# A change to a kernel

A Trainium2 kernel in raw Bass. Each change is traced through the code before it is run; then its result is given, and at the end why.

## The inputs

The reference program's inputs, by name, type and shape:

~~~text
L0_attn_x: float32 [2, 512, 256]
L0_attn_Wq: float32 [256, 256]
L0_attn_bq: float32 [256]
L0_attn_Wk: float32 [256, 256]
L0_attn_bk: float32 [256]
L0_attn_Wv: float32 [256, 256]
L0_attn_bv: float32 [256]
L0_ffn_gate_w: float32 [64, 256]
L0_ffn_w_gate_up: float32 [64, 352, 256]
L0_ffn_w_down: float32 [64, 256, 176]
L0_ffn_ws_gate_up: float32 [704, 256]
L0_ffn_ws_down: float32 [256, 352]
~~~

## The kernel

This version passes the check below. Parts that the changes do not touch are left out, as marked.

~~~python
from contextlib import ExitStack
import concourse.bass as bass
from concourse import mybir
P = 128
T, H = 1024, 256
NC = T // P
E, TOPK, F = 64, 6, 176
FS = 352
HEADS, D = 8, 32
HG = P // D
NG = H // P
SEQ_CHUNKS = 4
D16 = E // 2
ROW = H + E + D16
EXTRA = 1
TILES = E + EXTRA
RING = 16
TILE_BITS = 7
F1 = P
F2 = F - F1
W1C = 2 * 2 * F + H
Y_BUFS = 30
SCATTER_LAG = 3
SCATTER_SKIPPED = (1, 4, 7)
KS_SLOT = 2
BIG = 3.0e38
UNCHOSEN = 4096.0
SKIP = 8192
PAIRS = NC // 2
C32 = {}
_at = 0
for _n, _w in (("ident", P), ("dest_first", 1), ("mask8", 8), ("iota_e", E), ("iota_s", P), ("gc", NG), ("kscale", HEADS), ("qscale", NG * P), ("decay", HEADS * P)):
    C32[_n] = (_at, _at + _w)
    _at += _w
C32W = _at
C32_LATE = C32["gc"][0]
C32_FIRST = C32["mask8"][0]
AHEAD = 8
FIRST_LOADS = 12
WARM_UP = 14
PACE = 3
LOOP_PACE = 2
# ... lines 43 to 48 left out
def build(nc, x, wq, wkv, bq, bkv, gate, sgu, sdn, w1, w2, c32, c16, out):
    f32, f16, i32, i16 = mybir.dt.float32, mybir.dt.float16, mybir.dt.int32, mybir.dt.int16
    ALU = mybir.AluOpType
    ACT = mybir.ActivationFunctionType
    AX = mybir.AxisListType.X
    table = nc.dram_tensor("table", [T, ROW], f32, kind="Internal").ap()
    parts = nc.dram_tensor("parts", [T * TOPK, H], f32, kind="Internal").ap()
    with ExitStack() as ctx:
        def sb(name, shape, dt=f32):
            return ctx.enter_context(nc.sbuf_tensor(name, shape, dt))
        def sem(name):
            return ctx.enter_context(nc.semaphore(name))
        k32 = sb("k32", [P, C32W])
        k16 = sb("k16", [P, C16W], f16)
        def c_32(n):
            return k32[:, C32[n][0]:C32[n][1]]
        def c_16(n):
            return k16[:, C16[n][0]:C16[n][1]]
        ident = c_32("ident")
        def slab(name, words):
            return sb(name, [P, words])
        def view(s, at, *dims, dt=f32):
            n = 1
            for d in dims:
                n *= d
            v = s[:, at:at + n * mybir.dt.size(dt) // 4]
            if dt != f32:
                v = v.bitcast(dt)
            names = "abcd"[:len(dims)]
            return v.rearrange(f"p ({' '.join(names)}) -> p {' '.join(names)}", **dict(zip(names, dims)))
        tab_slab = slab("tab_slab", NC * ROW)
        tab = view(tab_slab, 0, NC, ROW)
        tab16 = view(tab_slab, 0, NC, 2 * ROW, dt=i16)
        x_again = view(tab_slab, 0, NC, H)
        x_slab = slab("x_slab", NC * H)
        x_sb = view(x_slab, 0, NC, H)
        qT = view(x_slab, 0, NG, T)
        xnT = sb("xnT", [P, NG, T])
        stats = sb("stats", [P, NC, 6])
        mv = sb("mv", [P, NC, 2])
        rs = sb("rs", [P, 4, NC])
        gate_sb = sb("gate_sb", [P, NG, E])
        early_w = slab("early_w", 3 * NG * H)
        wq_sb = view(early_w, 0, NG, H)
        wkv_sb = view(early_w, NG * H, NG, 2 * H)
        bq_sb = sb("bq_sb", [P, NG])
        bkv_sb = sb("bkv_sb", [P, 2 * H])
        sdn_sb = sb("sdn_sb", [P, 3, H])
        LG = NC * (E + 2)
        NE = NC * E
        route = slab("route", 2 * LG + 2 * NE)
        lg = view(route, 0, NC, E + 2)
        lgm = view(route, LG, NC, E + 2)
        ex = view(route, 2 * LG, NC, E)
        exm = view(route, 2 * LG + NE, NC, E)
        rank_i = sb("rank_i", [P, NE], i32)
        digits = slab("digits", AHEAD * ROW)
        lo_i = view(digits, 0, NE, dt=i32)
        hi_i = view(digits, NE, NE, dt=i32)
        lo_h = view(digits, 2 * NE, NE, dt=f16)
        hi_h = view(digits, 2 * NE + NE // 2, NE, dt=f16)
        ov_sel = view(route, NE, NC, E)
        dest = view(route, 0, NE)
# ... lines 112 to 140 left out
        with nc.sbuf_tensor("w1_ring", [P, RING * W1C], f32) as ring:
            w1_sb = view(ring, 0, RING, W1C)
        with nc.sbuf_tensor("first_slots", [P, FIRST_LOADS * W1C], f32), \
                nc.sbuf_tensor("xn_hi", [P, NG, T], f32) as xn_hi, nc.sbuf_tensor("xn_lo0", [P, T], f32) as xn_lo0:
            pass
        qsT = sb("qsT", [P, NG, T])
        kT = sb("kT", [P, NG, T])
        sact_hi, sact_lo = sb("sact_hi", [P, 3, T]), sb("sact_lo", [P, 3, T])
        sdn_hi = sb("sdn_hi", [P, 3, H])
        pT = sb("pT", [P, 4, HG * P])
        end_of_ring = slab("end_of_ring", RING * W1C - 2 * NG * T - 6 * T - 3 * H - 4 * HG * P)
        with nc.sbuf_tensor("first_w2_slots", [P, FIRST_LOADS * H], f32), \
                nc.sbuf_tensor("wkv_lo", [P, NG, 2 * H], f32) as wkv_lo:
            pass
        w2_slab = slab("w2_slab", RING * H)
        w2_sb = view(w2_slab, 0, RING, H)
        ks = view(w2_slab, KS_SLOT * H, NC, H)
        stmp = view(w2_slab, (KS_SLOT + NC) * H, 2, 512)
        o_slots = (0, 1, KS_SLOT + NC + 4, KS_SLOT + NC + 5, *range(KS_SLOT + NC, KS_SLOT + NC + 4))
        o_parts = [w2_slab[:, n * H:(n + 1) * H] for n in o_slots]
        gcol = sb("gcol", [P, AHEAD], i32)
        rows = view(digits, 0, AHEAD, ROW)
        rows16 = view(digits, 0, AHEAD, 2 * ROW, dt=i16)
        xT_both = sb("xT_both", [P, 4, H])
        xT, xT_lo = xT_both[:, 0:2, :], xT_both[:, 2:4, :]
        wkv_hi = xT_both.rearrange("p (k a) h -> p k (a h)", k=NG)
        sdn_lo = xT_both[:, 0:3, :]
        sg = sb("sg", [P, 2, F])
        act_slab = slab("act_slab", 8 * P)
        act = view(act_slab, 0, 2, 2 * P)
        aT = view(act_slab, 4 * P, 2, 2 * P)
        total = view(act_slab, 0, 2, H)
        with nc.sbuf_tensor("xn_lo1", [P, T], f32) as xn_lo1:
            xn_lo = (xn_lo0, xn_lo1)
        product_slab = slab("product_slab", 4 * H)
        sprod = view(product_slab, 0, 2, 2 * H)
        kv = sb("kv", [P, NC, 2 * H])
        with nc.sbuf_tensor("one_hots", [P, 24 * NE // 2], f32) as hots:
            lo_hot = view(hots, 0, NC * 8, 16, 8, dt=f16)
            hi_hot = view(hots, 16 * NE // 2, 8, NC, E, dt=f16)
        w_split = slab("w_split", 6 * 4 * F)
        w_hi = view(w_split, 0, 4, 4 * F)
        w_lo = view(w_split, 4 * 4 * F, 2, 4 * F)
        part_sb = [view(slab_, at, 2, TOPK // 2, H)
                   for slab_, at in ((early_w, 0), (w_split, 0), (w_split, TOPK * H), (digits, 0))]
        sgu_sb = sb("sgu_sb", [P, NG, 2 * FS])
        end_of_hots = slab("end_of_hots", 3 * H)
        def blocks(s, first, count):
            return [s[:, first + n * H:first + (n + 1) * H] for n in range(count)]
        y_bufs = blocks(early_w, 0, 5) + blocks(product_slab, 0, 4) + blocks(route, 0, 2)
        y_bufs += blocks(route, 6 * H, 2) + blocks(early_w, 5 * H, 1) + blocks(route, 2 * H, 2)
        y_bufs += blocks(tab_slab, 0, NC * ROW // H) + blocks(end_of_hots, 0, 3)
        assert len(y_bufs) == Y_BUFS
        Y_PRODUCTS, Y_STATES, Y_SELECT = range(5, 9), (9, 10, 14, 15), (14, 15)
        banks = ctx.enter_context(nc.psum_tensor("ps", [P, 8, 512], f32))
        ps = [banks[:, b, :] for b in range(8)]
        pair_in = [sem(f"pair_in{q}") for q in range(PAIRS)]
        ident_in = sem("ident_in")
        c16_in = sem("c16_in")
        c32_in = sem("c32_in")
        gate_in = sem("gate_in")
        wq_in = sem("wq_in")
        wkv_in = sem("wkv_in")
# ... lines 204 to 227 left out
        gu_ps, sg_sb, act_sb = sem("gu_ps"), sem("sg_sb"), sem("act_sb")
        aT_ps, aT_sb = sem("aT_ps"), sem("aT_sb")
        y_ps, y_sb = sem("y_ps"), sem("y_sb")
        y_out = [sem(f"y_out{b}") for b in range(Y_BUFS)]
        dest_ready = sem("dest_ready")
        scol_ready, ov_dest_ready = sem("scol_ready"), sem("ov_dest_ready")
        parts_added = [sem(f"parts_added{q}") for q in range(PAIRS)]
        w2_zero = sem("w2_zero")
        ov_hot_ready, ov_list_ps, ov_idx_ready, ov_expert_ready = (
            sem("ov_hot_ready"), sem("ov_list_ps"), sem("ov_idx_ready"), sem("ov_expert_ready"))
        ov_rows_in, ov_w_in = sem("ov_rows_in"), sem("ov_w_in")
        x_again_in = sem("x_again_in")
        sgu_ps, stmp_sb = sem("sgu_ps"), sem("stmp_sb")
        kvb_ready, qs_ready, ks_ready = sem("kvb_ready"), sem("qs_ready"), sem("ks_ready")
        prod_sb, shi_sb, slo_sb = sem("prod_sb"), sem("shi_sb"), sem("slo_sb")
        sdn_hi_ready, sdn_lo_ready = sem("sdn_hi_ready"), sem("sdn_lo_ready")
        kT_ps, kT_sb = sem("kT_ps"), sem("kT_sb")
        s_ps, p_sb = sem("s_ps"), sem("p_sb")
        o_ps, st_ps, st_sb = sem("o_ps"), sem("st_ps"), sem("st_sb")
        total_ready, x_sum, res_sb, last_sb = sem("total_ready"), sem("x_sum"), sem("res_sb"), sem("last_sb")
        o_sb, state_zero = sem("o_sb"), sem("state_zero")
        st_sum = sem("st_sum")
        out_done = sem("out_done")
        waited = sem("waited")
        x_v = x.rearrange("(c p) h -> p c h", p=P)
        out_v = out.rearrange("(c p) h -> p c h", p=P)
        parts_v = parts.rearrange("(p c k) h -> p c k h", c=NC, k=TOPK)
        table_v = table.rearrange("(c p) h -> p c h", p=P)
        def rr(ap):
            return ap.bitcast(mybir.dt.float32r)
        def bc(ap, shape):
            return ap.unsqueeze(2).to_broadcast(shape)
        ov_steps = sem("ov_steps")
        LO_POOL = 3
        LISTED = (4,)
        def y_stores(b):
            return 16 * len(range(b, TILES, Y_BUFS))
        block = ctx.enter_context(nc.Block())
        @block.sync
        def _(sp):
            for n in range(4):
                sp.dma_start(x_sb[:, 2 * n:2 * n + 2, :], x_v[:, 2 * n:2 * n + 2, :]).then_inc(pair_in[n], 16)
            sp.dma_start(k32[:, 0:C32_FIRST], c32[:, 0:C32_FIRST]).then_inc(ident_in, 16)
            sp.dma_start(gate_sb[:], gate).then_inc(gate_in, 16)
            sp.dma_start(wq_sb[:], wq).then_inc(wq_in, 16)
            sp.dma_start(bq_sb[:], bq).then_inc(bias_in, 16)
            sp.dma_start(bkv_sb[:], bkv.partition_broadcast(P)).then_inc(bias_in, 16)
            sp.dma_start(k16[:], c16).then_inc(c16_in, 16)
            sp.dma_start(wkv_sb[:], wkv).then_inc(wkv_in, 16)
            sp.dma_start(k32[:, C32_FIRST:C32_LATE], c32[:, C32_FIRST:C32_LATE]).then_inc(c32_in, 16)
            def load_expert(slot, e):
                sp.dma_start(w1_sb[:, slot, :], w1[e, :, :]).then_inc(w_in[slot], 16)
                sp.dma_start(w2_sb[0:F2, slot, :], w2[e, :, :]).then_inc(w_in[slot], 16)
# ... lines 281 to 288 left out
            def slot_free(t):
                sp.wait_ge(y_ps, t + 1)
                sp.sem_inc(waited, 1)
            with sp.Fori(0, E // RING - 1) as i:
                for s in range(RING):
                    slot_free(i * RING + s)
                    sp.wait_ge(w_in[(s - LOOP_PACE) % RING], i * 32 + (64 if s >= LOOP_PACE else 32))
                    e = i * RING + (RING + s)
                    sp.dma_start(w1_sb[:, s, :], w1[bass.ds(e, 1), :, :].rearrange("a p c -> p (a c)"))\
# ... lines 298 to 327 left out
                    sp.dma_start(w1_sb[:, 0, :], w1[bass.ds(e, 1), :, :].rearrange("a p c -> p (a c)"))\
                        .then_inc(ov_w_in, 16)
                    sp.dma_start(w2_sb[0:F2, 0, :], w2[bass.ds(e, 1), :, :].rearrange("a p c -> p (a c)"))\
                        .then_inc(ov_w_in, 16)
            sp.wait_ge(y_ps, n_ov + TILES)
            sp.sem_inc(waited, 1)
            sp.wait_ge(y_out[0], n_ov * 16 + y_stores(0))
            sp.sem_inc(waited, 1)
            for b in range(1, Y_BUFS):
                sp.wait_ge(y_out[b], y_stores(b))
            for q in range(PAIRS):
                sp.dma_start(part_sb[q], parts_v[:, 2 * q:2 * q + 2, 0:TOPK // 2, :]).then_inc(pair_in[q], 16)
            for n in range(2):
                sp.dma_start(x_again[:, 4 * n:4 * n + 4, :], x_v[:, 4 * n:4 * n + 4, :]).then_inc(x_again_in, 16)
            for c in range(NC):
                if c < NC - 1:
                    sp.wait_ge(res_sb, c + 1)
                else:
                    sp.wait_ge(last_sb, 1)
                sp.dma_start(out_v[:, c, :], x_again[:, c, :]).then_inc(out_done, 16)
            sp.wait_ge(out_done, 16 * NC)
        @block.gpsimd
        def _(pool):
            nc.gpsimd.memset(zero[:], 0.0).then_inc(zero_ready, 1)
            nc.gpsimd.memset(silu_try[:], 0.0).then_inc(zero_ready, 1)
            nc.gpsimd.memset(w2_slab[:, 0:FIRST_LOADS * H], 0.0).then_inc(w2_zero, 1)
            nc.gpsimd.memset(act[:], 0.0).then_inc(zero_ready, 1)
            pool.wait_ge(xn_ready, NC)
            pool.dma_start(table_v[:, :, 0:H], tab[:, :, 0:H]).then_inc(table_out, 16)
            G = nc.gpsimd
# ... lines 358 to 373 left out
            pool.wait_ge(columns_ready, 2)
            pool.dma_start(table_v[:, :, H:ROW], tab[:, :, H:ROW]).then_inc(table_out, 16)
            pool.wait_ge(hot_ready, 2)
            nc.gpsimd.memset(rows[:], 0.0).then_inc(zero_ready, 1)
            pool.wait_ge(zero_ready, 4)
            pool.wait_ge(table_out, 32)
            def gather(r):
                pool.indirect_dma_start(
                    out=rows[:, r, :], out_offset=None, in_=table,
                    in_offset=bass.IndirectOffsetOnAxis(ap=gcol[:, r:r + 1], axis=0),
                    bounds_check=T - 1, oob_is_err=False).then_inc(rows_in[r], 16)
            pool.wait_ge(gcol_ready, 1)
            for r in range(AHEAD):
                gather(r)
            def fetch(t, k):
                pool.wait_ge(gcol_ready, t + 2)
                gather(k % AHEAD)
            def scatter(t):
                pool.wait_ge(scol_ready, t + 1)
                pool.wait_ge(y_sb, t + 1)
                pool.indirect_dma_start(
                    out=parts, out_offset=bass.IndirectOffsetOnAxis(ap=scol[:, t:t + 1], axis=0),
                    in_=y_bufs[t % Y_BUFS], in_offset=None, bounds_check=T * TOPK - 1,
                    oob_is_err=False).then_inc(y_out[t % Y_BUFS], 16)
            scattered = 0
            for t in range(TILES - AHEAD):
# ... lines 400 to 407 left out
            with pool.If(n_ov > 0):
                with pool.Fori(0, n_ov) as j:
                    pool.wait_ge(ov_idx_ready, j + 1)
                    pool.sem_inc(waited, 1)
                    pool.indirect_dma_start(
                        out=rows[:, 0, :], out_offset=None, in_=table,
                        in_offset=bass.IndirectOffsetOnAxis(ap=ov_idx[:, 0:1], axis=0),
                        bounds_check=T - 1, oob_is_err=False).then_inc(ov_rows_in, 16)
                    pool.wait_ge(y_sb, j + (TILES + 1))
                    pool.wait_ge(ov_dest_ready, j + 1)
                    pool.sem_inc(waited, 1)
                    pool.indirect_dma_start(
                        out=parts, out_offset=bass.IndirectOffsetOnAxis(ap=ov_idx[:, 1:2], axis=0),
                        in_=y_bufs[0], in_offset=None, bounds_check=T * TOPK - 1,
                        oob_is_err=False).then_inc(y_out[0], 16)
            for q in range(PAIRS):
                pool.wait_ge(pair_in[q], 32)
                pool.dma_start(part_sb[q], parts_v[:, 2 * q:2 * q + 2, TOPK // 2:TOPK, :], accum_op=ALU.add)\
                    .then_inc(parts_added[q], 16)
            for c in range(NC - 1):
                pool.wait_ge(o_sb, c + 1)
                pool.wait_ge(x_sum, c // 2 + 1)
                G.tensor_tensor(x_again[:, c, :], o_parts[c], x_again[:, c, :], ALU.add).then_inc(res_sb, 1)
        @block.scalar
        def _(act_e):
            act_e.wait_ge(var_ready, 1)
            nc.scalar.activation(rs[:, 1, :], rs[:, 0, :], ACT.Sqrt).then_inc(std_ready, 1)
            for n in range(2):
                act_e.wait_ge(xnT_ps, n + 1)
# ... lines 437 to 464 left out
            def split_w(i, k):
                t = i * RING + k
                act_e.wait_ge(w_in[k % RING], i * 32 + 32 * (k // RING + 1))
                if not (isinstance(t, int) and t < 4):
                    act_e.wait_ge(gu_ps, t - 3)
                nc.scalar.copy(rr(w_hi[:, k % 4, :]), w1_sb[:, k % RING, 0:4 * F]).then_inc(whi_sb, 1)
            def evac_xT(t, k):
                act_e.wait_ge(xT_ps, t + 1)
                if not (isinstance(t, int) and t < 2):
                    act_e.wait_ge(gu_ps, t - 1)
                nc.scalar.copy(rr(xT[:, k % 2, :]), ps[k % 2][:, 0:H]).then_inc(xT_sb, 1)
            def silu(t, k):
                act_e.wait_ge(gu_ps, t + 1)
                if not (isinstance(t, int) and t < 2):
                    act_e.wait_ge(act_sb, t - 1)
                nc.scalar.activation(sg[:, k % 2, :], ps[2 + k % 2][:, 0:F], ACT.Silu).then_inc(sg_sb, 1)
            def evac_aT(t, k):
                act_e.wait_ge(aT_ps, t + 1)
                if not (isinstance(t, int) and t < 2):
                    act_e.wait_ge(y_ps, t - 1)
                nc.scalar.copy(aT[:, k % 2, :], ps[4 + k % 2][:, 0:2 * P]).then_inc(aT_sb, 1)
            def evac_y(t):
                act_e.wait_ge(y_ps, t + 1)
                if t >= Y_BUFS:
                    act_e.wait_ge(y_out[t % Y_BUFS], 16 * (t // Y_BUFS))
                nc.scalar.copy(y_bufs[t % Y_BUFS], ps[6 + t % 2][:, 0:H]).then_inc(y_sb, 1)
            for c in range(NC):
                act_e.wait_ge(kv_ps, c + 1)
# ... lines 493 to 501 left out
            def expert_act(i, k, ahead=3):
                t = i * RING + k
                if not (isinstance(t, int) and t < 2):
                    evac_y(t - 2)
                if ahead >= 3:
                    split_w(i, k + 3)
                if ahead >= 1:
                    silu(t + 1, k + 1)
                if ahead >= 2:
                    evac_xT(t + 2, k)
                evac_aT(t, k)
# ... lines 513 to 518 left out
            with act_e.If(n_ov > 0):
                with act_e.Fori(0, n_ov) as j:
# ... lines 521 to 529 left out
                    act_e.wait_ge(y_out[0], j * 16 + y_stores(0))
                    nc.scalar.copy(y_bufs[0], ps[6][:, 0:H]).then_inc(y_sb, 1)
            act_e.wait_ge(y_ps, n_ov + TILES)
            act_e.wait_ge(kvb_ready, NC)
            act_e.wait_ge(shared_in, 96)
            def scale_k(h, chunks):
                nc.scalar.activation(ks[:, chunks, h * D:(h + 1) * D], kv[:, chunks, h * D:(h + 1) * D], ACT.Identity,
                                     scale=c_32("kscale")[:, h:h + 1]).then_inc(ks_ready, 1)
# ... lines 538 to 540 left out
            def high_product(n):
                rows_n = P if n % 3 < 2 else last
                act_e.wait_ge(prod_sb, n + 1)
                nc.scalar.copy(rr(sact_hi[0:rows_n, n % 3, (n // 3) * 512:(n // 3 + 1) * 512]),
                               sprod[0:rows_n, n % 2, :]).then_inc(shi_sb, 1)
# ... lines 546 to 563 left out
            def evac_state(c, g):
                m = c % SEQ_CHUNKS
                act_e.wait_ge(st_ps, NG * (c - c // SEQ_CHUNKS) + g + 1)
                if c >= SEQ_CHUNKS:
                    act_e.wait_ge(st_sum, NG * max(m, 1))
                    if m == 0:
                        act_e.wait_ge(o_ps, 2 * 2)
                for h in range(HG):
                    rows_h, cols_h = slice(h * D, (h + 1) * D), slice(h * D, (h + 1) * D)
                    dst = state[rows_h, 0, g, cols_h] if m == 0 else st_new[rows_h, m - 1, g, cols_h]
                    ins = nc.scalar.copy(dst, ps[6 + g][rows_h, cols_h])
                ins.then_inc(st_sb, 1)
            def evac_o(c):
                act_e.wait_ge(o_ps, 2 * (c + 1))
                nc.scalar.copy(o_parts[c], ps[4 + c % 2][:, 0:H]).then_inc(o_sb, 1)
            act_e.wait_ge(state_zero, 2)
            act_e.wait_ge(prod_sb, 6)
# ... lines 581 to 588 left out
        def _(dve):
            step = [0]
            def link(ins):
                step[0] += 1
                ins.then_inc(dve_step, 1)
                dve.wait_ge(dve_step, step[0])
            V = nc.vector
            for c in range(NC):
                if c % 2 == 0:
                    dve.wait_ge(pair_in[c // 2], 16)
                ins = V.bn_stats(stats[:, c, :], x_sb[:, c, :])
            link(ins)
            for c in range(NC):
                ins = V.bn_aggr(mv[:, c, :], stats[:, c, :])
            link(ins)
            V.tensor_scalar(rs[:, 0, :], mv[:, :, 1], 1e-5, None, ALU.add).then_inc(var_ready, 1)
            dve.wait_ge(std_ready, 1)
            link(V.reciprocal(rs[:, 2, :], rs[:, 1, :]))
# ... lines 607 to 624 left out
            link(V.tensor_scalar(neg_max[:], top8[:, :, 0], -1.0, None, ALU.mult))
            V.memset(top8[:, :, TOPK:8], BIG).then_inc(shifted_ready, 1)
            dve.wait_ge(shifted_ready, 1)
            for c in range(NC):
# ... lines 629 to 634 left out
            flat = chosen[:].rearrange("p c e -> p (c e)")
            V.tensor_tensor_scan(dest, flat, flat, c_32("dest_first"), ALU.add, ALU.max).then_inc(dest_ready, 1)
            dve.wait_ge(rank_ps, 1)
            link(V.scalar_tensor_tensor(rank_i[:], chosen[:].rearrange("p c e -> p (c e)"), -UNCHOSEN, ps[5][:],
# ... lines 639 to 663 left out
            def indices(lst, tmp, g_out):
                link(V.tensor_scalar(tmp, lst, 0.0, float(SKIP + 1), ALU.is_equal, ALU.mult))
                return V.scalar_tensor_tensor(g_out, lst, -1.0, tmp, ALU.add, ALU.add)
            link(indices(ps[4][:, 0:E], pad[:, 0:E], gidx[:, 0:E]))
            V.tensor_copy(gcol[:], gidx[:, 0:AHEAD]).then_inc(gcol_ready, 1)
            V.tensor_copy(rank_f[:], rank_i[:])
            dve.wait_ge(rank_ps, 2)
# ... lines 671 to 673 left out
            link(V.tensor_tensor_scan(ov[:, 1, :], ov_ones[:], ov[:, 0, :], 0.0, ALU.mult, ALU.add))
            V.tensor_scalar(ov_n[:], ov[0:1, 1, E - 1:E], float(-EXTRA), 0.0, ALU.add, ALU.max).then_inc(ov_ready, 1)
            V.tensor_tensor(ov[:, 2, :], ov[:, 1, :], ov[:, 0, :], ALU.subtract).then_inc(counts_read, 1)
            dve.wait_ge(counts_read, 1)
            def gate_up(t, k, comb):
                dve.wait_ge(sg_sb, t + 1)
                if not (isinstance(t, int) and t < 2):
                    dve.wait_ge(aT_ps, t - 1)
                V.scalar_tensor_tensor(act[:, k % 2, 0:F], ps[2 + k % 2][:, F:2 * F], comb, sg[:, k % 2, :],
                                       ALU.mult, ALU.mult).then_inc(act_sb, 1)
            def w_low(t, k):
                dve.wait_ge(whi_sb, t + 1)
                if not (isinstance(t, int) and t < 2):
                    dve.wait_ge(gu_ps, t - 1)
                V.tensor_tensor(rr(w_lo[:, k % 2, :]), w1_sb[:, k % RING, 0:4 * F], w_hi[:, k % 4, :],
                                ALU.subtract).then_inc(wlo_sb, 1)
            def x_low(t, k):
                dve.wait_ge(xT_sb, t + 1)
                V.tensor_tensor(rr(xT_lo[:, k % 2, :]), ps[k % 2][:, 0:H], xT[:, k % 2, :], ALU.subtract)\
                    .then_inc(xlo_sb, 1)
            def extra_expert(n, chained):
                chained(V.tensor_scalar(ov_one[:, n, :], ov[:, 1, :], ov_j[:], None, ALU.is_gt))
                chained(V.scalar_tensor_tensor(ov_one[:, n, :], ov[:, 2, :], ov_j[:], ov_one[:, n, :],
                                               ALU.is_le, ALU.mult))
                chained(V.tensor_tensor(ov[:, 3, :], ov_one[:, n, :], c_32("iota_e"), ALU.mult))
                chained(V.tensor_reduce(ov_s[:, 0:1], ov[:, 3, :], AX, ALU.add))
                V.tensor_copy(ov_e[:, n:n + 1], ov_s[0:1, 0:1]).then_inc(ov_expert_ready, 1)
            def extra_base(n, chained):
                chained(V.tensor_tensor(ov[:, 3, :], ov_one[:, n, :], ov[:, 2, :], ALU.mult))
                chained(V.tensor_reduce(ov_s[:, 1:2], ov[:, 3, :], AX, ALU.add))
                chained(V.scalar_tensor_tensor(ov_first[:, n:n + 1], ov_s[:, 1:2], float(-P), ov_base[:],
                                               ALU.mult, ALU.add))
                V.tensor_scalar(ov_j[:], ov_j[:], 1.0, None, ALU.add)
                chained(V.tensor_scalar(ov_base[:], ov_base[:], float(P), None, ALU.add))
            def extra_select(n, chained):
                chained(V.tensor_tensor(ov_sel[:], rank_f[:].rearrange("p (c e) -> p c e", e=E),
                                        ov_one[:, n, :].unsqueeze(1).to_broadcast([P, NC, E]), ALU.mult))
            def extra_place(n, chained):
                chained(V.tensor_reduce(ov_rank[:], ov_sel[:], AX, ALU.add))
                chained(V.tensor_scalar(ov_adj[:], ov_rank[:], ov_first[:, n:n + 1], None, ALU.subtract))
            def hot_half(n):
                part, shape = slice(n * (NC // 2), (n + 1) * (NC // 2)), [P, NC // 2, P]
                return V.tensor_tensor(ov_hot[:, part, :], c_32("iota_s").unsqueeze(1).to_broadcast(shape),
                                       bc(ov_adj[:, part], shape), ALU.is_equal)
            def extra_hot(n, chained):
                hot_half(0)
            def extra_hot_rest(n, chained):
                hot_half(1).then_inc(ov_hot_ready, 1)
            def extra_weight(r, n, chained):
                chained(V.tensor_tensor(ov_comb[:], rows[:, r, H:H + E], ov_one[:, n, :], ALU.mult))
                chained(V.tensor_reduce(ov_s[:, 4:5], ov_comb[:], AX, ALU.add))
            def extra_dest(r, n, chained):
                chained(V.tensor_tensor(ov_comb[:], rows16[:, r, 2 * (H + E):2 * ROW], ov_one[:, n, :], ALU.mult))
                chained(V.tensor_reduce(ov_s[:, 5:6], ov_comb[:], AX, ALU.add))
            def extra_indices(n, bank):
                dve.wait_ge(ov_list_ps, n + 1)
                lst = bank[:, H:H + 1]
                link(indices(lst, pad[:, E + n:E + n + 1], gidx[:, E + n:E + n + 1]))
            def bias_kv(c):
                part = kv[:, c, :] if isinstance(c, int) else kv[:, bass.ds(c, 1), :].rearrange("p a h -> p (a h)")
                V.tensor_tensor(part, part, bkv_sb[:], ALU.add).then_inc(kvb_ready, 1)
            pieces = (extra_expert, extra_base, extra_select, extra_place, extra_hot, extra_hot_rest)
            w_low(0, 0)
            dve.wait_ge(kv_ps, NC)
            V.memset(w2_slab[:, FIRST_LOADS * H:RING * H], 0.0).then_inc(w2_zero, 1)
            x_low(0, 0)
            dve.wait_ge(zero_ready, 3)
# ... lines 741 to 766 left out
            PIECES_FROM, BIAS_FROM, BIAS_EVERY = 6, 16, 4
# ... lines 768 to 779 left out
                def olink(ins):
                    count[0] += 1
                    ins.then_inc(ov_steps, 1)
                    dve.wait_ge(ov_steps, j * OV_LINKS + count[0])
# ... lines 784 to 802 left out
            OV_LINKS = 16
# ... lines 804 to 810 left out
            def low_product(n):
                rows_n = P if n % 3 < 2 else last
                cols = slice((n // 3) * 512, (n // 3 + 1) * 512)
                dve.wait_ge(shi_sb, n + 1)
                V.tensor_tensor(rr(sact_lo[0:rows_n, n % 3, cols]), sprod[0:rows_n, n % 2, :],
                                sact_hi[0:rows_n, n % 3, cols], ALU.subtract).then_inc(slo_sb, 1)
            def scale_q(g):
                V.tensor_tensor(qsT[:, g, :].rearrange("p (c i) -> p c i", i=P),
                                qT[:, g, :].rearrange("p (c i) -> p c i", i=P),
                                c_32("qscale")[:, g * P:(g + 1) * P].unsqueeze(1).to_broadcast([P, NC, P]),
                                ALU.mult).then_inc(qs_ready, 1)
            def sum_parts(q):
                pair = slice(2 * q, 2 * q + 2)
                dve.wait_ge(parts_added[q], 16)
                if q >= 1:
                    dve.wait_ge(x_sum, q)
                link(V.tensor_tensor(total[:], part_sb[q][:, :, 0, :], part_sb[q][:, :, 1, :], ALU.add))
                V.tensor_tensor(total[:], total[:], part_sb[q][:, :, 2, :], ALU.add).then_inc(total_ready, 1)
                if q == 0:
                    dve.wait_ge(x_again_in, 32)
                dve.wait_ge(total_ready, q + 1)
                V.tensor_tensor(x_again[:, pair, :], total[:], x_again[:, pair, :], ALU.add).then_inc(x_sum, 1)
            def finish(c):
                dve.wait_ge(o_sb, c + 1)
                dve.wait_ge(x_sum, PAIRS)
                V.tensor_tensor(x_again[:, c, :], o_parts[c], x_again[:, c, :], ALU.add).then_inc(last_sb, 1)
            LAST_SUMS = [[], [], [], [0], [1], [2], [3], []]
            def decayed(c):
                dve.wait_ge(s_ps, c + 1)
                for g in range(NG):
                    u = 2 * c + g
                    if u >= 4:
                        dve.wait_ge(o_ps, u - 3)
                    V.tensor_tensor(pT[:, u % 4, :].rearrange("p (h i) -> p h i", i=P),
                                    banks[:, 0:HG, g * P:(g + 1) * P],
                                    c_32("decay")[:, g * HG * P:(g + 1) * HG * P].rearrange("p (h i) -> p h i", i=P),
                                    ALU.mult).then_inc(p_sb, 1)
# ... lines 848 to 877 left out
            def sum_state(c):
                m = c % SEQ_CHUNKS
                if c >= SEQ_CHUNKS and m == 1:
                    dve.wait_ge(o_ps, 2 * SEQ_CHUNKS)
                for g in range(NG):
                    dve.wait_ge(st_sb, NG * (c - c // SEQ_CHUNKS) + g + 1)
                    if m == 2:
                        dve.wait_ge(st_sum, NG * (c // SEQ_CHUNKS) * 2 + g + 1)
                    V.scalar_tensor_tensor(state[:, m, g, :], state[:, m - 1, g, :], c_32("gc")[:, g:g + 1],
                                           st_new[:, m - 1, g, :], ALU.mult, ALU.add).then_inc(st_sum, 1)
            decayed(0)
            for c in range(NC):
                if c + 1 < NC:
                    decayed(c + 1)
                for n in LAST_SUMS[c]:
                    sum_parts(n)
                if (c + 1) % SEQ_CHUNKS in (1, 2):
                    sum_state(c + 1)
            finish(NC - 1)
        @block.tensor
        def _(pe):
            mm = nc.tensor.matmul
            pe.wait_ge(zero_ready, 1)
            for _ in range(WARM_UP):
                mm(ps[7][:, 0:H], zero[:, 0:P], zero[:], start=True, stop=True)
# ... lines 903 to 919 left out
            def q_unit(m):
                g, n = m // 2, m % 2
                if m >= 2:
                    pe.wait_ge(q_sb, m - 1)
                for k in range(NG):
                    ins = mm(ps[m % 2][:], wq_sb[:, k, g * P:(g + 1) * P], xnT[:, k, n * 512:(n + 1) * 512],
                             start=(k == 0), stop=(k == NG - 1))
                ins.then_inc(q_ps, 1)
# ... lines 928 to 944 left out
            def kv_chunk(c):
                if c >= 4:
                    pe.wait_ge(kv_sb, c - 3)
                part = slice(c * P, (c + 1) * P)
                for k in range(NG):
                    passes = ((xn_hi[:, k, part], wkv_hi), (xn_lo[k][:, part], wkv_hi), (xn_hi[:, k, part], wkv_lo))
                    for n, (a, b) in enumerate(passes):
                        ins = mm(ps[c % 4][:], rr(a), rr(b[:, k, :]), start=(k == 0 and n == 0),
                                 stop=(k == NG - 1 and n == 2))
                ins.then_inc(kv_ps, 1)
# ... lines 955 to 970 left out
            def trans_x(t, k, rows_sem, rows_val, r):
                pe.wait_ge(rows_sem, rows_val)
                if not (isinstance(t, int) and t < 2):
                    pe.wait_ge(xlo_sb, t - 1)
                for h in range(NG):
                    ins = nc.tensor.transpose(ps[k % 2][:, h * P:(h + 1) * P], rows[:, r, h * P:(h + 1) * P], ident)
                ins.then_inc(xT_ps, 1)
# ... lines 978 to 991 left out
            def trans_act(t, k):
                pe.wait_ge(act_sb, t + 1)
                if not (isinstance(t, int) and t < 2):
                    pe.wait_ge(aT_sb, t - 1)
                for h in range(2):
                    ins = nc.tensor.transpose(ps[4 + k % 2][:, h * P:(h + 1) * P],
                                              act[:, k % 2, h * P:(h + 1) * P], ident)
                ins.then_inc(aT_ps, 1)
            def token_list(bank):
                for c in range(NC):
                    ins = mm(bank[:, H:H + 1], ov_hot[:, c, :], k16[:, C16["tokc"][0] + c:C16["tokc"][0] + c + 1],
                             start=(c == 0), stop=(c == NC - 1))
                ins.then_inc(ov_list_ps, 1)
            def down(t, k, slot, listed=None):
                if not (isinstance(t, int) and t < 2):
                    pe.wait_ge(y_sb, t - 1)
                if listed is not None:
                    pe.wait_ge(ov_hot_ready, listed + 1)
                    token_list(ps[6 + k % 2])
                pe.wait_ge(aT_sb, t + 1)
                mm(ps[6 + k % 2][:, 0:H], aT[:, k % 2, 0:P], w1_sb[:, slot, 4 * F:W1C], start=True, stop=False)
                mm(ps[6 + k % 2][:, 0:H], aT[:, k % 2, P:2 * P], w2_sb[:, slot, :],
                   start=False, stop=True).then_inc(y_ps, 1)
            pe.wait_ge(kv_sb, NC)
            pe.wait_ge(gcol_ready, 1)
            trans_x(0, 0, rows_in[0], 16, 0)
            gate_up(0, 0, 0, w_in[0], 32)
            trans_x(1, 1, rows_in[1], 16, 1)
            def expert_pe(i, k, ahead=2, first=False, listed=None):
                t = i * RING + k
                if ahead >= 1:
                    k1 = k + 1
                    gate_up(t + 1, k1, k1 % RING, w_in[k1 % RING], i * 32 + 32 * (k1 // RING + 1))
                if ahead >= 2:
                    k2 = k + 2
                    trans_x(t + 2, k2, rows_in[k2 % AHEAD], i * (16 * (RING // AHEAD)) + 16 * (k2 // AHEAD + 1),
                            k2 % AHEAD)
                trans_act(t, k)
                if not first:
                    down(t - 1, k - 1, (k - 1) % RING, listed)
# ... lines 1032 to 1074 left out
            def scores(c):
                if c >= 1:
                    pe.wait_ge(p_sb, 2 * c)
                for g in range(NG):
                    at = g * P
                    for h in range(HG):
                        rows_h = slice(h * D, (h + 1) * D)
                        ins = mm(ps[h][:, at:at + P], kT[rows_h, g, c * P:(c + 1) * P],
                                 qT[rows_h, g, c * P:(c + 1) * P], start=True, stop=True)
                ins.then_inc(s_ps, 1)
            def shared_down(c):
                if c >= 2:
                    pe.wait_ge(o_sb, c - 1)
                if c % 4 == 0:
                    pe.wait_ge(slo_sb, 3 if c < 4 else 6)
                for f in range(3):
                    fw = P if f < 2 else FS - 2 * P
                    for n, (a, b) in enumerate(((sact_hi, sdn_hi), (sact_lo, sdn_hi), (sact_hi, sdn_lo))):
                        mm(ps[4 + c % 2][:, 0:H], rr(a[0:fw, f, c * P:(c + 1) * P]), rr(b[0:fw, f, :]),
                           start=(f == 0 and n == 0), stop=False)
            def states(c):
                m = c % SEQ_CHUNKS
                if m >= SEQ_CHUNKS - 1:
                    return
                done = NG * (c - c // SEQ_CHUNKS)
                for g in range(NG):
                    if c >= 1:
                        pe.wait_ge(st_sb, done - NG + g + 1)
                    mm(ps[6 + g][:, 0:P], ks[:, c, g * P:(g + 1) * P], kv[:, c, H + g * P:H + (g + 1) * P],
                       start=True, stop=True).then_inc(st_ps, 1)
            def outputs(c):
                m = c % SEQ_CHUNKS
# ... lines 1107 to 1138 left out
def _constants():
# ... lines 1140 to 1147 left out
    a["iota_e"] = np.tile(np.arange(E), (P, 1))
    a["iota_s"] = np.tile(np.arange(P), (P, 1))
# ... lines 1150 to 1165 left out
def kernel(**inputs):
# ... lines 1167 to 1169 left out
    v = {n.replace("L0_attn_", "").replace("L0_ffn_", ""): np.asarray(a) for n, a in inputs.items()}
    def halves(w):
        return np.ascontiguousarray(w.reshape(NG, P, -1).transpose(1, 0, 2))
    c32, c16 = _constants()
# ... lines 1174 to 1190 left out
    args = [nc.dram_tensor(f"in_{n}", a.shape, mybir.dt.from_np(a.dtype), kind="ExternalInput").ap()
            for n, a in arrays.items()]
    out = nc.dram_tensor("out", (T, H), mybir.dt.float32, kind="ExternalOutput").ap()
# ... lines 1194 to 1197 left out
~~~

## The check

Each version is built for the chip and then run in the instruction-level simulator with its race detector on. The run must end, and the outputs must be finite and agree with the reference within bounds. A version can fail by a data race, a semaphore race, a deadlock, NaN or inf, wrong values, a read of memory that it has not written, or a refusal by the build. The simulator fills memory that was never written with NaN and refuses most reads of bytes that still belong to an earlier tile.

## Change 1, to the kernel above

~~~diff
--- before.py
+++ after.py
@@ -27,6 +27,7 @@
 UNCHOSEN = 4096.0
 SKIP = 8192
 PAIRS = NC // 2
+PAIR_BUFS = 3
 C32 = {}
 _at = 0
 for _n, _w in (("ident", P), ("dest_first", 1), ("mask8", 8), ("iota_e", E), ("iota_s", P), ("gc", NG), ("kscale", HEADS), ("qscale", NG * P), ("decay", HEADS * P)):
@@ -76,10 +77,12 @@
                 v = v.bitcast(dt)
             names = "abcd"[:len(dims)]
             return v.rearrange(f"p ({' '.join(names)}) -> p {' '.join(names)}", **dict(zip(names, dims)))
-        tab_slab = slab("tab_slab", NC * ROW)
+        long_slab = slab("long_slab", 3 * NG * H + NC * ROW + AHEAD * ROW)
+        early_w = long_slab[:, 0:3 * NG * H]
+        tab_slab = long_slab[:, 3 * NG * H:3 * NG * H + NC * ROW]
+        digits = long_slab[:, 3 * NG * H + NC * ROW:]
         tab = view(tab_slab, 0, NC, ROW)
         tab16 = view(tab_slab, 0, NC, 2 * ROW, dt=i16)
-        x_again = view(tab_slab, 0, NC, H)
         x_slab = slab("x_slab", NC * H)
         x_sb = view(x_slab, 0, NC, H)
         qT = view(x_slab, 0, NG, T)
@@ -88,7 +91,6 @@
         mv = sb("mv", [P, NC, 2])
         rs = sb("rs", [P, 4, NC])
         gate_sb = sb("gate_sb", [P, NG, E])
-        early_w = slab("early_w", 3 * NG * H)
         wq_sb = view(early_w, 0, NG, H)
         wkv_sb = view(early_w, NG * H, NG, 2 * H)
         bq_sb = sb("bq_sb", [P, NG])
@@ -102,7 +104,6 @@
         ex = view(route, 2 * LG, NC, E)
         exm = view(route, 2 * LG + NE, NC, E)
         rank_i = sb("rank_i", [P, NE], i32)
-        digits = slab("digits", AHEAD * ROW)
         lo_i = view(digits, 0, NE, dt=i32)
         hi_i = view(digits, NE, NE, dt=i32)
         lo_h = view(digits, 2 * NE, NE, dt=f16)
@@ -149,6 +150,7 @@
         sdn_hi = sb("sdn_hi", [P, 3, H])
         pT = sb("pT", [P, 4, HG * P])
         end_of_ring = slab("end_of_ring", RING * W1C - 2 * NG * T - 6 * T - 3 * H - 4 * HG * P)
+        x_again = view(end_of_ring, 0, NC, H)
         with nc.sbuf_tensor("first_w2_slots", [P, FIRST_LOADS * H], f32), \
                 nc.sbuf_tensor("wkv_lo", [P, NG, 2 * H], f32) as wkv_lo:
             pass
@@ -158,6 +160,7 @@
         stmp = view(w2_slab, (KS_SLOT + NC) * H, 2, 512)
         o_slots = (0, 1, KS_SLOT + NC + 4, KS_SLOT + NC + 5, *range(KS_SLOT + NC, KS_SLOT + NC + 4))
         o_parts = [w2_slab[:, n * H:(n + 1) * H] for n in o_slots]
+        o_pairs = [view(w2_slab, n * H, 2, H) for n in o_slots[::2]]
         gcol = sb("gcol", [P, AHEAD], i32)
         rows = view(digits, 0, AHEAD, ROW)
         rows16 = view(digits, 0, AHEAD, 2 * ROW, dt=i16)
@@ -169,7 +172,7 @@
         act_slab = slab("act_slab", 8 * P)
         act = view(act_slab, 0, 2, 2 * P)
         aT = view(act_slab, 4 * P, 2, 2 * P)
-        total = view(act_slab, 0, 2, H)
+        res = view(act_slab, 0, 2, 2, H)
         with nc.sbuf_tensor("xn_lo1", [P, T], f32) as xn_lo1:
             xn_lo = (xn_lo0, xn_lo1)
         product_slab = slab("product_slab", 4 * H)
@@ -181,20 +184,21 @@
         w_split = slab("w_split", 6 * 4 * F)
         w_hi = view(w_split, 0, 4, 4 * F)
         w_lo = view(w_split, 4 * 4 * F, 2, 4 * F)
-        part_sb = [view(slab_, at, 2, TOPK // 2, H)
-                   for slab_, at in ((early_w, 0), (w_split, 0), (w_split, TOPK * H), (digits, 0))]
-        sgu_sb = sb("sgu_sb", [P, NG, 2 * FS])
-        end_of_hots = slab("end_of_hots", 3 * H)
+        part_sb = [view(s_, at, 2, TOPK * H) for s_, at in ((w_split, 0), (long_slab, 0), (long_slab, 2 * TOPK * H))]
+        sgu_slab = slab("sgu_slab", NG * 2 * FS + 3 * H)
+        sgu_sb = view(sgu_slab, 0, NG, 2 * FS)
+        end_of_hots = sgu_slab[:, NG * 2 * FS:]
+        halves = view(sgu_slab, 0, 2, 3 * H)
         def blocks(s, first, count):
             return [s[:, first + n * H:first + (n + 1) * H] for n in range(count)]
         y_bufs = blocks(early_w, 0, 5) + blocks(product_slab, 0, 4) + blocks(route, 0, 2)
-        y_bufs += blocks(route, 6 * H, 2) + blocks(early_w, 5 * H, 1) + blocks(route, 2 * H, 2)
+        y_bufs += blocks(route, 2 * H, 2) + blocks(route, 6 * H, 2) + blocks(early_w, 5 * H, 1)
         y_bufs += blocks(tab_slab, 0, NC * ROW // H) + blocks(end_of_hots, 0, 3)
         assert len(y_bufs) == Y_BUFS
-        Y_PRODUCTS, Y_STATES, Y_SELECT = range(5, 9), (9, 10, 14, 15), (14, 15)
+        Y_PRODUCTS, Y_STATES, Y_SELECT = range(5, 9), (9, 10, 11, 12), (11, 12)
         banks = ctx.enter_context(nc.psum_tensor("ps", [P, 8, 512], f32))
         ps = [banks[:, b, :] for b in range(8)]
-        pair_in = [sem(f"pair_in{q}") for q in range(PAIRS)]
+        x_in = [sem(f"x_in{n}") for n in range(4)]
         ident_in = sem("ident_in")
         c16_in = sem("c16_in")
         c32_in = sem("c32_in")
@@ -231,7 +235,8 @@
         y_out = [sem(f"y_out{b}") for b in range(Y_BUFS)]
         dest_ready = sem("dest_ready")
         scol_ready, ov_dest_ready = sem("scol_ready"), sem("ov_dest_ready")
-        parts_added = [sem(f"parts_added{q}") for q in range(PAIRS)]
+        parts_in = [sem(f"parts_in{n}") for n in range(PAIR_BUFS)]
+        parts_read = sem("parts_read")
         w2_zero = sem("w2_zero")
         ov_hot_ready, ov_list_ps, ov_idx_ready, ov_expert_ready = (
             sem("ov_hot_ready"), sem("ov_list_ps"), sem("ov_idx_ready"), sem("ov_expert_ready"))
@@ -244,14 +249,14 @@
         kT_ps, kT_sb = sem("kT_ps"), sem("kT_sb")
         s_ps, p_sb = sem("s_ps"), sem("p_sb")
         o_ps, st_ps, st_sb = sem("o_ps"), sem("st_ps"), sem("st_sb")
-        total_ready, x_sum, res_sb, last_sb = sem("total_ready"), sem("x_sum"), sem("res_sb"), sem("last_sb")
+        sum_ready, res_sb = sem("sum_ready"), sem("res_sb")
         o_sb, state_zero = sem("o_sb"), sem("state_zero")
         st_sum = sem("st_sum")
         out_done = sem("out_done")
         waited = sem("waited")
         x_v = x.rearrange("(c p) h -> p c h", p=P)
         out_v = out.rearrange("(c p) h -> p c h", p=P)
-        parts_v = parts.rearrange("(p c k) h -> p c k h", c=NC, k=TOPK)
+        parts_v = parts.rearrange("(p c k) h -> p c (k h)", c=NC, k=TOPK)
         table_v = table.rearrange("(c p) h -> p c h", p=P)
         def rr(ap):
             return ap.bitcast(mybir.dt.float32r)
@@ -266,7 +271,7 @@
         @block.sync
         def _(sp):
             for n in range(4):
-                sp.dma_start(x_sb[:, 2 * n:2 * n + 2, :], x_v[:, 2 * n:2 * n + 2, :]).then_inc(pair_in[n], 16)
+                sp.dma_start(x_sb[:, 2 * n:2 * n + 2, :], x_v[:, 2 * n:2 * n + 2, :]).then_inc(x_in[n], 16)
             sp.dma_start(k32[:, 0:C32_FIRST], c32[:, 0:C32_FIRST]).then_inc(ident_in, 16)
             sp.dma_start(gate_sb[:], gate).then_inc(gate_in, 16)
             sp.dma_start(wq_sb[:], wq).then_inc(wq_in, 16)
@@ -331,21 +336,26 @@
                         .then_inc(ov_w_in, 16)
             sp.wait_ge(y_ps, n_ov + TILES)
             sp.sem_inc(waited, 1)
+            sp.dma_start(x_again[:], x_v).then_inc(x_again_in, 16)
             sp.wait_ge(y_out[0], n_ov * 16 + y_stores(0))
             sp.sem_inc(waited, 1)
             for b in range(1, Y_BUFS):
                 sp.wait_ge(y_out[b], y_stores(b))
-            for q in range(PAIRS):
-                sp.dma_start(part_sb[q], parts_v[:, 2 * q:2 * q + 2, 0:TOPK // 2, :]).then_inc(pair_in[q], 16)
+            def load_parts(q):
+                b = q % PAIR_BUFS
+                sp.dma_start(part_sb[b], parts_v[:, 2 * q:2 * q + 2, :]).then_inc(parts_in[b], 16)
+            for q in range(PAIR_BUFS):
+                load_parts(q)
+            for q in range(PAIR_BUFS, PAIRS):
+                sp.wait_ge(parts_read, q - PAIR_BUFS + 1)
+                load_parts(q)
+            for q in range(PAIRS - 1):
+                sp.wait_ge(res_sb, q + 1)
+                sp.dma_start(out_v[:, 2 * q:2 * q + 2, :], res[:, q % 2, :, :]).then_inc(out_done, 16)
             for n in range(2):
-                sp.dma_start(x_again[:, 4 * n:4 * n + 4, :], x_v[:, 4 * n:4 * n + 4, :]).then_inc(x_again_in, 16)
-            for c in range(NC):
-                if c < NC - 1:
-                    sp.wait_ge(res_sb, c + 1)
-                else:
-                    sp.wait_ge(last_sb, 1)
-                sp.dma_start(out_v[:, c, :], x_again[:, c, :]).then_inc(out_done, 16)
-            sp.wait_ge(out_done, 16 * NC)
+                sp.wait_ge(res_sb, PAIRS + n)
+                sp.dma_start(out_v[:, NC - 2 + n, :], res[:, (PAIRS - 1) % 2, n, :]).then_inc(out_done, 16)
+            sp.wait_ge(out_done, 16 * (PAIRS + 1))
         @block.gpsimd
         def _(pool):
             nc.gpsimd.memset(zero[:], 0.0).then_inc(zero_ready, 1)
@@ -420,14 +430,6 @@
                         out=parts, out_offset=bass.IndirectOffsetOnAxis(ap=ov_idx[:, 1:2], axis=0),
                         in_=y_bufs[0], in_offset=None, bounds_check=T * TOPK - 1,
                         oob_is_err=False).then_inc(y_out[0], 16)
-            for q in range(PAIRS):
-                pool.wait_ge(pair_in[q], 32)
-                pool.dma_start(part_sb[q], parts_v[:, 2 * q:2 * q + 2, TOPK // 2:TOPK, :], accum_op=ALU.add)\
-                    .then_inc(parts_added[q], 16)
-            for c in range(NC - 1):
-                pool.wait_ge(o_sb, c + 1)
-                pool.wait_ge(x_sum, c // 2 + 1)
-                G.tensor_tensor(x_again[:, c, :], o_parts[c], x_again[:, c, :], ALU.add).then_inc(res_sb, 1)
         @block.scalar
         def _(act_e):
             act_e.wait_ge(var_ready, 1)
@@ -595,7 +597,7 @@
             V = nc.vector
             for c in range(NC):
                 if c % 2 == 0:
-                    dve.wait_ge(pair_in[c // 2], 16)
+                    dve.wait_ge(x_in[c // 2], 16)
                 ins = V.bn_stats(stats[:, c, :], x_sb[:, c, :])
             link(ins)
             for c in range(NC):
@@ -820,21 +822,27 @@
                                 c_32("qscale")[:, g * P:(g + 1) * P].unsqueeze(1).to_broadcast([P, NC, P]),
                                 ALU.mult).then_inc(qs_ready, 1)
             def sum_parts(q):
-                pair = slice(2 * q, 2 * q + 2)
-                dve.wait_ge(parts_added[q], 16)
+                part, pair = part_sb[q % PAIR_BUFS], res[:, q % 2, :, :]
                 if q >= 1:
-                    dve.wait_ge(x_sum, q)
-                link(V.tensor_tensor(total[:], part_sb[q][:, :, 0, :], part_sb[q][:, :, 1, :], ALU.add))
-                V.tensor_tensor(total[:], total[:], part_sb[q][:, :, 2, :], ALU.add).then_inc(total_ready, 1)
-                if q == 0:
-                    dve.wait_ge(x_again_in, 32)
-                dve.wait_ge(total_ready, q + 1)
-                V.tensor_tensor(x_again[:, pair, :], total[:], x_again[:, pair, :], ALU.add).then_inc(x_sum, 1)
-            def finish(c):
+                    dve.wait_ge(sum_ready, q)
+                dve.wait_ge(parts_in[q % PAIR_BUFS], 16 * (q // PAIR_BUFS + 1))
+                V.tensor_tensor(halves, part[:, :, 0:3 * H], part[:, :, 3 * H:6 * H], ALU.add).then_inc(parts_read, 1)
+                dve.wait_ge(parts_read, q + 1)
+                link(V.tensor_tensor(halves[:, :, 0:H], halves[:, :, 0:H], halves[:, :, H:2 * H], ALU.add))
+                if q >= 2:
+                    dve.wait_ge(out_done, 16 * (q - 1))
+                V.tensor_tensor(pair, halves[:, :, 0:H], halves[:, :, 2 * H:3 * H], ALU.add).then_inc(sum_ready, 1)
+            def finish(q):
+                dve.wait_ge(o_sb, 2 * q + 2)
+                dve.wait_ge(sum_ready, q + 1)
+                V.tensor_tensor(res[:, q % 2, :, :], res[:, q % 2, :, :], o_pairs[q], ALU.add).then_inc(res_sb, 1)
+            def finish_one(c):
+                one = res[:, (c // 2) % 2, c % 2, :]
                 dve.wait_ge(o_sb, c + 1)
-                dve.wait_ge(x_sum, PAIRS)
-                V.tensor_tensor(x_again[:, c, :], o_parts[c], x_again[:, c, :], ALU.add).then_inc(last_sb, 1)
-            LAST_SUMS = [[], [], [], [0], [1], [2], [3], []]
+                dve.wait_ge(sum_ready, PAIRS)
+                V.tensor_tensor(one, one, o_parts[c], ALU.add).then_inc(res_sb, 1)
+            LAST_SUMS = [[], [], [], [(sum_parts, 0)], [(finish, 0), (sum_parts, 1)], [(finish, 1), (sum_parts, 2)],
+                         [(finish, 2), (sum_parts, 3)], [(finish_one, 6)]]
             def decayed(c):
                 dve.wait_ge(s_ps, c + 1)
                 for g in range(NG):
@@ -889,11 +897,11 @@
             for c in range(NC):
                 if c + 1 < NC:
                     decayed(c + 1)
-                for n in LAST_SUMS[c]:
-                    sum_parts(n)
+                for what, n in LAST_SUMS[c]:
+                    what(n)
                 if (c + 1) % SEQ_CHUNKS in (1, 2):
                     sum_state(c + 1)
-            finish(NC - 1)
+            finish_one(NC - 1)
         @block.tensor
         def _(pe):
             mm = nc.tensor.matmul
@@ -1087,11 +1095,14 @@
                     pe.wait_ge(o_sb, c - 1)
                 if c % 4 == 0:
                     pe.wait_ge(slo_sb, 3 if c < 4 else 6)
+                if c == 0:
+                    pe.wait_ge(x_again_in, 16)
+                mm(ps[4 + c % 2][:, 0:H], ident, x_again[:, c, :], start=True, stop=False)
                 for f in range(3):
                     fw = P if f < 2 else FS - 2 * P
                     for n, (a, b) in enumerate(((sact_hi, sdn_hi), (sact_lo, sdn_hi), (sact_hi, sdn_lo))):
                         mm(ps[4 + c % 2][:, 0:H], rr(a[0:fw, f, c * P:(c + 1) * P]), rr(b[0:fw, f, :]),
-                           start=(f == 0 and n == 0), stop=False)
+                           start=False, stop=False)
             def states(c):
                 m = c % SEQ_CHUNKS
                 if m >= SEQ_CHUNKS - 1:
~~~

### Trace

1. Hunks in order.
 - `PAIR_BUFS = 3` is added.
 - `early_w`, `tab_slab` and `digits` become slices of one `long_slab`. `x_again` moves to `end_of_ring`.
 - `o_pairs` is added over `o_slots[::2]`. `res` replaces `total` in `act_slab`.
 - `part_sb` becomes three buffers of `2 * TOPK * H` words. `sgu_slab` joins `sgu_sb` and `end_of_hots`, with `halves` over its start.
 - `y_bufs` entries 11 to 15 are permuted, with `Y_STATES` and `Y_SELECT`.
 - `x_in`, `parts_in`, `parts_read` and `sum_ready` replace `pair_in`, `parts_added`, `total_ready`, `x_sum` and `last_sb`.
 - SP loads `x_again` once, loads parts through a ring of three, and stores three pairs plus two single chunks.
 - The Pool accumulate DMAs and residual adds go.
 - DVE gets new `sum_parts`, `finish`, `finish_one` and `LAST_SUMS`.
 - PE adds `mm(ps[4 + c % 2][:, 0:H], ident, x_again[:, c, :], start=True, stop=False)`.

2. Sizes. ROW = 256+64+32 = 352, so `long_slab` is 1536+2816+2816 = 7168 words, the sum of the three old slabs. `sgu_slab` is 1408+768 = 2176, again the old sum, so space does not grow. `part_sb` takes 3072 words at `w_split` 0 (of 4224) and at `long_slab` 0 and 3072, ending at 6144 of 7168. `res` is 2·2·256 = 1024 = 8·128. `halves` is 1536 of 2176. All fit.

3. `x_again` in `end_of_ring`. W1C = 4·176+256 = 960 and the ring is 15360 words. The items before it take 4096+6144+768+2048 = 13056, leaving 2304, and 2048 are needed. The bytes are those of W1 slots 13 to 15. Could a slot still be in use when the load starts? SP first does `sp.wait_ge(y_ps, n_ov + TILES)`. Each `y_ps` follows aT, act, gu, and the split and low passes of its tile, so every reader of those slots has finished, and each reader waited for its loads. `first_slots`, `xn_hi` and `xn_lo0` under that range are used far earlier.

4. `x_again` on PE. The added matmul reads fp32 `ident` and `x_again` from SBUF, both legal. It waits `x_again_in` 16 at c = 0, which is the whole increment of the one DMA. `start=True` moves to this matmul and the fp32r matmuls then use `start=False`; the Trainium skill's PSUM page states that the first matmul of a group clears the bits and later ones accumulate. The bank's earlier reader is covered for c ≥ 2 by `pe.wait_ge(o_sb, c - 1)`. For c = 0 and 1 the waits that stood in front are as before. The residual enters once, since the Pool add is gone.

5. Parts buffers. `parts_v` merges k and h, which are contiguous. The `long_slab` parts cover y buffers in `early_w` and `tab_slab`, and rows 0 to 5 of `digits`. SP waits every `y_out[b]` for its full `y_stores(b)` before `load_parts(0)`. The rows were read by transposes that precede the final `y_ps`. `w_split` was read by gate-up matmuls that also precede it.

6. `halves` overlaps `sgu_sb` and 128 words of y buffer 27. Is PE done reading `sgu_sb`? `sum_parts(0)` runs at c = 3 after `decayed(4)`, which waits `s_ps` 5. The shared gate-up products were already consumed by the `prod_sb`/`shi_sb`/`slo_sb` chain. Buffer 27 was drained before `parts_in` could rise. This overlay holds.

7. The y permutation. Indices 11 and 12 are now route words 512 to 1023, exactly `ov_sel`. Indices 9 to 12 are route 0 to 1023, the same bytes the old 9, 10, 14, 15 named. `evac_y(11)` now writes the select bytes three tiles sooner. `PIECES_FROM` is 6, and place is the fourth of six pieces; one piece per tile would put it at tile 9. `expert_dve` and `ov_body`, which would show the schedule, are left out. The printed lines show no conflict here.

8. Counts. `load_parts(3)` reuses buffer 0 after `parts_read` 1, and DVE then waits `parts_in[0]` 32. Its first 16 were consumed before the second load was issued, so that wait is clean. `o_slots[::2]` is 0, 14, 10, 12, and each pair is adjacent, matching `o_parts`. `res_sb` goes 1, 2, 3 from `finish` and 4, 5 from `finish_one`, matching SP's `PAIRS + n`. The final wait is 16·5 = 80 for five stores.

9. Deadlock. `finish(0)` at c = 4 needs `o_sb` 2, `finish(1)` at c = 5 needs 4, `finish(2)` at c = 6 needs 6, and `finish_one(6)` at c = 7 needs 7. Each chunk's `decayed` was issued at least one trip before. SP passes `parts_read` 1 before its stores, and DVE supplies it in `sum_parts(0)`. No cycle shows in the printed lines; `outputs` is partly left out.

10. Reuse of `res`. `sum_parts(2)` writes `res[:, 0]` again after
 `dve.wait_ge(out_done, 16 * (q - 1))`, that is 16. This is meant to prove that the store of pair 0 has finished reading `res[:, 0]`. Which increments can supply those 16? DVE's order at c = 5 is `[(finish, 1), (sum_parts, 2)]`, so `finish(1)` has already been issued and raises `res_sb` to 2. SP runs `sp.wait_ge(res_sb, q + 1)` and the store with `.then_inc(out_done, 16)` for q = 0, then q = 1, with no wait on `out_done` between. The pair 1 store can therefore be in flight on the same semaphore while DVE waits for 16.

11. Is there an order between the two stores? Both come from SP. The Trainium skill's DMA page says that a DMA's 16 counts come from engines finishing independently, that completion is not FIFO per issuing engine, and that two in-flight DMAs sharing one semaphore let a wait for the first pass on the second's counts. It prescribes one semaphore per in-flight slot. Does another wait force pair 0 home before the pair 1 store? `finish(1)` waits only `o_sb` 4 and `sum_ready` 2. `sum_parts(1)` has q = 1 and skips the `out_done` wait. PE and ACT never wait on `out_done`. Nothing separates them.

12. The next trip repeats it: `sum_parts(3)` waits 32 after `finish(2)` has released the pair 2 store, so 32 can be pairs 0 and 2, or 1 partly. The old code waited on `out_done` only for the grand total of 16·NC, which no mix could spoil. The `y_out`, `rows_in` and `parts_in` waits each use a semaphore per buffer.

13. Weighing. Layout, values, counts and the new matmul hold up on the printed lines. The `out_done` wait at 16 (then 32) is a threshold that increments of two unordered DMAs can meet, on the printed order itself. The overwrite of `res[:, 0]` under the pair 0 store would be its consequence, as a data race, but the ambiguous wait is the cause and comes first. The forecast is a semaphore race at `sum_parts(2)`. What remains uncertain is whether the detector treats stores of one queue as ordered.

Verdict before the run: it fails with a semaphore race (chance of passing: 14 in 100).

### Result

The version failed with a semaphore race.

~~~text
SemaphoreRace: DVE (I-3455) waits for semaphore $250 out_done >= 16, which can be met by SP (I-551) (incremented it to 16) and also by SP (I-553) (incremented it to 32): on hardware the wait may pass after either.
~~~

## Trying a fix

Step 10 found this fault: `out_done >= 16` is the `sum_parts(2)` wait, I-551 is the pair 0 store, I-553 the pair 1 store. Each `res` half needs its own completion semaphore; this also mends the wait for 32 in `sum_parts(3)`, without serializing the stores.

~~~diff
--- before.py
+++ after.py
@@ -253,5 +253,5 @@
         o_sb, state_zero = sem("o_sb"), sem("state_zero")
         st_sum = sem("st_sum")
-        out_done = sem("out_done")
+        out_done = [sem(f"out_done{n}") for n in range(2)]
         waited = sem("waited")
         x_v = x.rearrange("(c p) h -> p c h", p=P)
@@ -352,9 +352,11 @@
             for q in range(PAIRS - 1):
                 sp.wait_ge(res_sb, q + 1)
-                sp.dma_start(out_v[:, 2 * q:2 * q + 2, :], res[:, q % 2, :, :]).then_inc(out_done, 16)
+                sp.dma_start(out_v[:, 2 * q:2 * q + 2, :], res[:, q % 2, :, :]).then_inc(out_done[q % 2], 16)
             for n in range(2):
                 sp.wait_ge(res_sb, PAIRS + n)
-                sp.dma_start(out_v[:, NC - 2 + n, :], res[:, (PAIRS - 1) % 2, n, :]).then_inc(out_done, 16)
-            sp.wait_ge(out_done, 16 * (PAIRS + 1))
+                sp.dma_start(out_v[:, NC - 2 + n, :], res[:, (PAIRS - 1) % 2, n, :])\
+                    .then_inc(out_done[(PAIRS - 1) % 2], 16)
+            sp.wait_ge(out_done[0], 32)
+            sp.wait_ge(out_done[1], 48)
         @block.gpsimd
         def _(pool):
@@ -831,5 +833,5 @@
                 link(V.tensor_tensor(halves[:, :, 0:H], halves[:, :, 0:H], halves[:, :, H:2 * H], ALU.add))
                 if q >= 2:
-                    dve.wait_ge(out_done, 16 * (q - 1))
+                    dve.wait_ge(out_done[q % 2], 16 * (q // 2))
                 V.tensor_tensor(pair, halves[:, :, 0:H], halves[:, :, 2 * H:3 * H], ALU.add).then_inc(sum_ready, 1)
             def finish(q):
~~~

Both reuse waits become 16 on their own half's semaphore. The next store on either semaphore follows a `res_sb` increment that DVE issues after its reuse wait, so it cannot supply that count. The totals are 32 for pairs 0 and 2, and 48 for pair 1 plus two chunks. One semaphore is added, but the change removed more than it added. The permuted y buffers, whose schedule is partly left out, remain the main risk of a second fault. Chance of passing: 86 in 100.

The patched version passed the check.

The run confirms that the split semaphore removes the race and that the layout, matmul and permuted y buffers pass as a whole, though no hunk was tested alone; the patched version was not run on a chip. The patch cures the fault, adds no order between the stores of pairs 0 and 1, and gives up only one semaphore. "Each `res` half needs its own completion semaphore" is too strong: on one semaphore, SP could instead wait for 16 before the pair 1 store and for 32 before the pair 2 store, at the cost of their overlap. The first of these waits alone would leave the wait for 32 in `sum_parts(3)` open to counts from the pair 2 store.

## Why change 1 failed

The deciding rule is on the Trainium skill's DMA page: the counts of two DMAs in flight on one semaphore mix. For a wait for at least a count of DMA increments, another DMA's uncounted increment is safe only when it is ordered after the wait or after the counted increments; the pair 1 store is ordered after neither. So a chip could be harmed: DVE may overwrite `res[:, 0]` while the pair 0 store still reads it (not run on a chip). Before the change, `sp.wait_ge(out_done, 16 * NC)` waited only for the grand total.

The trace in hindsight. Steps 10 and 11 decided it, and both hold. Step 12 says "32 can be pairs 0 and 2, or 1 partly"; any mix of the three stores' 48 counts can make 32, so the wording is loose but the hazard is real. Step 3 is wrong in one detail: `first_slots` is 12·960 = 11520 words and ends before word 13056, so only `xn_hi` and `xn_lo0` lie under `x_again`. Step 4 gives the wrong reason for the residual entering once: the old residual came in through DVE's add of `total` and `x_again` in `sum_parts`, which the change drops too, while the Pool add brought in `o_parts`. Neither slip touches the cause. Recounted: 7168, 2176, 13056, 2304 and 80 hold. Step 7 rested on left-out `expert_dve` and `ov_body`, step 9 on `outputs`; the patched version keeps the y permutation and the order of finishes, and passes the check with them. The failing run settles the doubt about the detector for this wait: it does not treat the increments of these two stores of one queue as landing in order.

To carry over. When a change adds a wait on a partial count of a DMA semaphore, check whether another DMA on that semaphore, not counted by the wait, is ordered after the wait or after the counted increments. If it is ordered after neither, give it another semaphore or add that order.
